# Linear attention with two group normalisations and a residual, sixteen images

A Trainium2 kernel in raw Bass, and a series of changes to it. Each change is traced through the code, then its result is given.

The kernel treats sixteen images as eight pairs, each pair filling 128 partitions with two images of 64 channels. A software pipeline runs over the pairs: `at(j, u, lag)` turns a step into a pair p and a slot r, and many buffers hold two slots that alternate with r. PE computes keys, values, queries, context, folded weights and outputs into PSUM; ACT does the affine maps and exponentials; DVE does maxima, statistics and `finish`; GpSimd does low parts, key sums and second-norm coefficients; SP loads, stacks and stores. Each engine runs its own list, partly in a `Fori` loop through `run_pipeline`, with hand-ordered tails on PE and DVE. Counting semaphores, normally raised once per pair and awaited at p + 1 for data or at p - 1 for a free slot, order the engines.

## The inputs

The reference program's inputs, by name, type and shape:

~~~text
x: float32 [16, 64, 16, 16]
L0_conv_gn1_w: float32 [64]
L0_conv_gn1_b: float32 [64]
L0_conv_qkv_w: float32 [384, 64]
L0_conv_qkv_b: float32 [384]
L0_conv_out_w: float32 [64, 128]
L0_conv_out_b: float32 [64]
L0_conv_gn2_w: float32 [64]
L0_conv_gn2_b: float32 [64]
~~~

## The kernel

This version passes the check below.

~~~python
import numpy as np
import concourse.bass as bass
import concourse.mybir as mybir
from contextlib import ExitStack
F32 = mybir.dt.float32
F32R = mybir.dt.float32r
ALU = mybir.AluOpType
ACT = mybir.ActivationFunctionType
AX = mybir.AxisListType
IMAGES, CHANNELS, SIDE = 16, 64, 16
PIX = SIDE * SIDE
HEADS, DIM = 8, 16
HIDDEN = HEADS * DIM
PAIRS = IMAGES // 2
P = 2 * CHANNELS
CHUNKS = PIX // 128
BLOCKS = 2 * CHUNKS
GROUPS = 32
GROUP_CH = CHANNELS // GROUPS
EPS = 1e-5
QSCALE = DIM ** -0.5
GROUPED = ((0, 1), (1, 3), (3, 5), (5, 8))
DIRECT = 2
DMA = 16
GN1_W, GN1_B, OUT_B, GN2_W, GN2_B, PARAMS = range(6)
CENTER, AVG_IMAGE, HEAD_MASK, MATRICES = range(4)
def attention_kernel(nc, x, params, weights, b_qkv, matrices, out):
    ctx = ExitStack()
    with ctx:
        def sb(name, shape, dt=F32):
            return ctx.enter_context(nc.sbuf_tensor(name, shape, dt))
        def sem(name):
            return ctx.enter_context(nc.semaphore(name))
        x_sb = sb("x_sb", [P, PAIRS, PIX])
        par_avg = sb("par_avg", [P, PARAMS + P])
        par, avg_group = par_avg[:, 0:PARAMS], par_avg[:, PARAMS:PARAMS + P]
        mats = sb("mats", [P, MATRICES, P])
        w_all = sb("w_all", [P, 3 * HIDDEN + CHANNELS])
        w_f, wo_sb = w_all[:, 0:3 * HIDDEN], w_all[:, 3 * HIDDEN:]
        w_hi = sb("w_hi", [P, 3 * HIDDEN], F32R)
        w_lo = sb("w_lo", [P, 3 * HIDDEN], F32R)
        brow = sb("brow", [P, 3 * HIDDEN])
        bsplit = sb("bsplit", [P, 3 * HIDDEN], F32R)
        ones = sb("ones", [P, 512], F32R)
        xstat = sb("xstat", [P, PAIRS, 6])
        xmv = sb("xmv", [P, PAIRS, 2])
        dev = sb("dev", [P, PAIRS])
        dev2 = sb("dev2", [P, PAIRS])
        gvar = sb("gvar", [P, PAIRS])
        pow_in = sb("pow_in", [P, PAIRS, 2])
        rstd = sb("rstd", [P, PAIRS, 2])
        minus_half = sb("minus_half", [P, 2 * PAIRS])
        coef_a = sb("coef_a", [P, PAIRS])
        mean_a = sb("mean_a", [P, PAIRS])
        coef_b = sb("coef_b", [P, PAIRS])
        coef_p = sb("coef_p", [P, PAIRS])
        mean_r = sb("mean_r", [P, PAIRS])
        rest0 = sb("rest0", [P, PAIRS])
        xn = sb("xn", [P, 2, PIX])
        split = sb("split", [P, 2, 2, PIX], F32R)
        xt = sb("xt", [P, 2, 2, PIX], F32R)
        kmx = sb("kmx", [128, BLOCKS * HEADS])
        ek = sb("ek", [128, 2, BLOCKS * HIDDEN])
        tree = sb("tree", [128, BLOCKS * HEADS, 8])
        tree2 = sb("tree2", [128, BLOCKS * HEADS, 4])
        tree3 = sb("tree3", [128, BLOCKS * HEADS, 2])
        ks = sb("ks", [128, 2, BLOCKS * HEADS])
        rks = sb("rks", [128, BLOCKS * HEADS])
        vs = sb("vs", [128, 2, BLOCKS * HIDDEN])
        nqmax = sb("nqmax", [HIDDEN, 2, 2])
        eq = sb("eq", [HIDDEN, 2, 2, PIX])
        qs = sb("qs", [HIDDEN, 2, 2])
        rq = sb("rq", [HIDDEN, 2, 2])
        ctxm = sb("ctxm", [HIDDEN, 2, HIDDEN])
        fold = sb("fold", [HIDDEN, 2, 2, CHANNELS])
        ostat = sb("ostat", [P, 6])
        omv = sb("omv", [P, 2, 2])
        cdev = sb("cdev", [P, 2])
        msq = sb("msq", [P, 2])
        ve = sb("ve", [P, 2])
        orstd = sb("orstd", [P, 2])
        obc = sb("obc", [P, 1])
        tm = sb("tm", [P, 2])
        coef_q = sb("coef_q", [P, 2])
        coef_r = sb("coef_r", [P, 2])
        tt = sb("tt", [P, 2, PIX])
        res = sb("res", [P, 2, PIX])
        def bank(name, shape):
            return ctx.enter_context(nc.psum_tensor(name, shape, F32))
        kv_ps = [bank(f"kv_ps{u}", [128, BLOCKS, 2, HEADS, DIM]) for u in range(2)]
        q_ps = bank("q_ps", [128, 2, PIX])
        c_ps = bank("c_ps", [128, 512])
        o_ps = [bank(f"o_ps{u}", [128, 512]) for u in range(2)]
        MEAN, VAR = PIX, PIX + 1
        ctx_ps = c_ps[:, 0:2 * HIDDEN]
        fold_ps = c_ps[:, 2 * HIDDEN:2 * HIDDEN + 2 * CHANNELS]
        gavg_banks = (o_ps[0], o_ps[1]) * 2
        x_in = [sem(f"x_in{n}") for n in range(len(GROUPED))]
        par_in, mats_in, w_in, b_in = (sem(n) for n in ("par_in", "mats_in", "w_in", "b_in"))
        b_zero = sem("b_zero")
        ones_ready = sem("ones_ready")
        w_step = sem("w_step")
        w_ready = sem("w_ready")
        b_step = sem("b_step")
        b_ready = sem("b_ready")
        obc_done, obc_ready = sem("obc_done"), sem("obc_ready")
        xstat_ready, xmv_ready, gavg_done = sem("xstat_ready"), sem("xmv_ready"), sem("gavg_done")
        gn_step, pow_ready, rstd_ready = sem("gn_step"), sem("pow_ready"), sem("rstd_ready")
        coef_ready = sem("coef_ready")
        xn_ready, hi_ready, lo_ready = sem("xn_ready"), sem("hi_ready"), sem("lo_ready")
        xt_in = [sem(f"xt_in{u}") for u in range(2)]
        image1_done, kv_done, q_done = sem("image1_done"), sem("kv_done"), sem("q_done")
        kmax_ready, ksub_ready, kexp_ready = sem("kmax_ready"), sem("ksub_ready"), sem("kexp_ready")
        tree_step = sem("tree_step")
        ksum_ready, rks_ready, vs_ready = sem("ksum_ready"), sem("rks_ready"), sem("vs_ready")
        qmax_ready, qexp_ready, rq_ready = sem("qmax_ready"), sem("qexp_ready"), sem("rq_ready")
        ctx_done, ctxm_ready, fold_done, fold_ready = (
            sem("ctx_done"), sem("ctxm_ready"), sem("fold_done"), sem("fold_ready"))
        out_done, ostat_ready, omv_ready = sem("out_done"), sem("ostat_ready"), sem("omv_ready")
        cen_done, cdev_ready, msq_ready = sem("cen_done"), sem("cdev_ready"), sem("msq_ready")
        var_done, ve_ready, gn2_step, gn2_ready = (
            sem("var_done"), sem("ve_ready"), sem("gn2_step"), sem("gn2_ready"))
        tm_ready = sem("tm_ready")
        tt_ready, res_ready = sem("tt_ready"), sem("res_ready")
        stored = [sem(f"stored{u}") for u in range(2)]
        def at(j, u, lag):
            return 2 * j + u + lag, (u + lag) % 2, j + (u + lag) // 2
        def rows(image):
            return slice(image * CHANNELS, (image + 1) * CHANNELS)
        def there(p):
            return not isinstance(p, int) or 0 <= p < PAIRS
        def stacked(p):
            return not isinstance(p, int) or DIRECT <= p < PAIRS
        def wait(eng, semaphore, value):
            if not isinstance(value, int) or value > 0:
                eng.wait_ge(semaphore, value)
        def run_pipeline(eng, step, first, steady, last):
            a, b = steady if LOOPS else (last + 1, last + 1)
            for i in range(first, a):
                step(i // 2, i % 2)
            if b > a:
                with eng.Fori(a // 2, b // 2) as j:
                    for i in (a, a + 1):
                        step(j + (i // 2 - a // 2), i % 2)
            for i in range(b, last + 1):
                step(i // 2, i % 2)
        def group_of(p):
            return next(g for g, (a, b) in enumerate(GROUPED) if p < b) if isinstance(p, int) else len(GROUPED) - 1
        def of(tensor, p):
            return tensor[:, bass.ds(p, 1)]
        block = ctx.enter_context(nc.Block())
        @block.sync
        def _(sp):
            x_pair = x.rearrange("(p b) c n -> p (b c) n", b=2)
            o_pair = out.rearrange("(p b) c n -> p (b c) n", b=2)
            for n, (a, b) in enumerate(GROUPED):
                sp.dma_start(x_sb[:, a:b, :], x_pair[a:b].rearrange("p c n -> c p n")).then_inc(x_in[n], DMA)
            def stack(j, u):
                p, r, h = at(j, u, 2)
                if not stacked(p):
                    return
                wait(sp, hi_ready, p - 1)
                wait(sp, q_done, p - 1)
                for part in range(2):
                    if part:
                        wait(sp, lo_ready, p - 1)
                    for image in range(2):
                        sp.dma_start(xt[rows(part), r, image, :].bitcast(F32),
                                     split[rows(image), r, part, :].bitcast(F32)).then_inc(xt_in[r], DMA)
            def store(j, u):
                p, r, h = at(j, u, -3)
                if not there(p):
                    return
                wait(sp, res_ready, p + 1)
                sp.dma_start(o_pair[p], res[:, r, :]).then_inc(stored[r], DMA)
            def step(j, u):
                stack(j, u)
                store(j, u)
            run_pipeline(sp, step, 0, (4, 6), PAIRS + 2)
            for u in range(2):
                sp.wait_ge(stored[u], DMA * PAIRS // 2)
        @block.gpsimd
        def _(pool):
            nc.gpsimd.memset(brow[:], 0.0).then_inc(b_zero, 1)
            nc.gpsimd.memset(minus_half[:], -0.5)
            nc.gpsimd.memset(ones[:].bitcast(F32), 1.0).then_inc(ones_ready, 1)
            def group_rstd(g):
                a, b = GROUPED[g]
                pool.wait_ge(pow_ready, g + 1)
                nc.gpsimd.tensor_tensor(
                    rstd[:, a:b, :], pow_in[:, a:b, :],
                    minus_half[:, 2 * a:2 * b].rearrange("p (a t) -> p a t", t=2),
                    ALU.pow).then_inc(rstd_ready, 1)
            def low_part(j, u):
                p, r, h = at(j, u, 2)
                if not stacked(p):
                    return
                wait(pool, hi_ready, p - 1)
                nc.gpsimd.tensor_tensor(split[:, r, 1, :], xn[:, r, :], split[:, r, 0, :].bitcast(F32),
                                        ALU.subtract).then_inc(lo_ready, 1)
            def key_sums(j, u):
                p, r, h = at(j, u, 0)
                if not there(p) or (isinstance(p, int) and p == PAIRS - 1):
                    return
                wait(pool, kexp_ready, p + 1)
                wait(pool, tree_step, 3 * p)
                e = ek[:, r, :].rearrange("p (g d) -> p g d", d=DIM)
                nc.gpsimd.tensor_tensor(tree[:], e[:, :, 0:8], e[:, :, 8:16], ALU.add).then_inc(tree_step, 1)
                pool.wait_ge(tree_step, 3 * p + 1)
                nc.gpsimd.tensor_tensor(tree2[:], tree[:, :, 0:4], tree[:, :, 4:8],
                                        ALU.add).then_inc(tree_step, 1)
                pool.wait_ge(tree_step, 3 * p + 2)
                wait(pool, ksum_ready, p)
                nc.gpsimd.tensor_tensor(tree3[:], tree2[:, :, 0:2], tree2[:, :, 2:4],
                                        ALU.add).then_inc(tree_step, 1)
                pool.wait_ge(tree_step, 3 * p + 3)
                wait(pool, rks_ready, p - 1)
                nc.gpsimd.tensor_tensor(ks[:, r, :], tree3[:, :, 0], tree3[:, :, 1],
                                        ALU.add).then_inc(ksum_ready, 1)
            def gn2_coefficients(j, u):
                p, r, h = at(j, u, -3)
                if not there(p):
                    return
                wait(pool, ve_ready, p + 1)
                wait(pool, tm_ready, p + 1)
                wait(pool, tt_ready, p - 1)
                nc.gpsimd.tensor_tensor(orstd[:, r:r + 1], ve[:, r:r + 1], minus_half[:, 0:1],
                                        ALU.pow).then_inc(gn2_step, 1)
                pool.wait_ge(gn2_step, 2 * p + 1)
                nc.gpsimd.tensor_tensor(coef_q[:, r:r + 1], orstd[:, r:r + 1], par[:, GN2_W:GN2_W + 1],
                                        ALU.mult).then_inc(gn2_step, 1)
                pool.wait_ge(gn2_step, 2 * p + 2)
                nc.gpsimd.tensor_scalar(coef_r[:, r:r + 1], tm[:, r:r + 1], coef_q[:, r:r + 1],
                                        of(rest0, p), ALU.mult, ALU.add).then_inc(gn2_ready, 1)
            def step(j, u):
                low_part(j, u)
                gn2_coefficients(j, u)
                key_sums(j, u)
            pool.wait_ge(par_in, DMA)
            pool.wait_ge(ones_ready, 1)
            group_rstd(0)
            group_rstd(1)
            pool.wait_ge(w_step, 2)
            nc.gpsimd.tensor_tensor(w_lo[:], w_f, w_hi[:].bitcast(F32), ALU.subtract).then_inc(w_ready, 1)
            group_rstd(2)
            step(0, 0)
            group_rstd(3)
            run_pipeline(pool, step, 1, (4, 6), PAIRS + 2)
        @block.scalar
        def _(act):
            act.dma_start(par_avg[:], params).then_inc(par_in, DMA)
            act.dma_start(w_all[:], weights).then_inc(w_in, DMA)
            act.wait_ge(b_zero, 1)
            act.dma_start(brow[0:33:32, :], b_qkv).then_inc(b_in, DMA)
            act.dma_start(mats[:], matrices).then_inc(mats_in, DMA)
            act.preload_act_table(ACT.Exp)
            def split_weights():
                act.wait_ge(w_step, 1)
                nc.scalar.activation(w_hi[:], w_f[:], ACT.Copy).then_inc(w_step, 1)
            def affine(j, u):
                p, r, h = at(j, u, 3)
                if not there(p):
                    return
                wait(act, coef_ready, group_of(p) + 1)
                if stacked(p - 2):
                    wait(act, lo_ready, p - 3)
                else:
                    wait(act, q_done, p - 1)
                nc.scalar.activation(xn[:, r, :], x_sb[:, p, :], ACT.Identity, bias=of(coef_b, p),
                                     scale=of(coef_a, p)).then_inc(xn_ready, 1)
            def high_part(j, u):
                p, r, h = at(j, u, 3)
                if not stacked(p):
                    return
                wait(act, xn_ready, p + 1)
                wait(act, xt_in[r], 4 * DMA * (h - 1))
                nc.scalar.activation(split[:, r, 0, :], xn[:, r, :], ACT.Copy).then_inc(hi_ready, 1)
            def key_exp(j, u):
                p, r, h = at(j, u, 0)
                if not there(p):
                    return
                wait(act, ksub_ready, p + 1)
                nc.scalar.activation(ek[:, r, :], ek[:, r, :], ACT.Exp).then_inc(kexp_ready, 1)
            def query_exp(j, u):
                p, r, h = at(j, u, 0)
                if not there(p):
                    return
                wait(act, qmax_ready, p + 1)
                wait(act, out_done, p - 1)
                wait(act, rq_ready, p - 1)
                for image in range(2):
                    last = nc.scalar.activation(eq[:, r, image, :], q_ps[:, image, :], ACT.Exp,
                                                bias=nqmax[:, r, image:image + 1],
                                                accum_out=qs[:, r, image:image + 1])
                last.then_inc(qexp_ready, 1)
            def fold_copy(j, u):
                p, r, h = at(j, u, -1)
                if not there(p):
                    return
                wait(act, fold_done, p + 1)
                wait(act, rq_ready, p + 1)
                wait(act, out_done, p - 1)
                for image in range(2):
                    last = nc.scalar.activation(fold[:, r, image, :],
                                                fold_ps[:, image * CHANNELS:(image + 1) * CHANNELS],
                                                ACT.Copy, scale=rq[:, r, image:image + 1])
                last.then_inc(fold_ready, 1)
            def normalise(j, u):
                p, r, h = at(j, u, -3)
                if not there(p):
                    return
                wait(act, gn2_ready, p + 1)
                wait(act, res_ready, p - 1)
                nc.scalar.activation(tt[:, r, :], o_ps[r][:, 0:PIX], ACT.Identity,
                                     bias=coef_r[:, r:r + 1], scale=coef_q[:, r:r + 1]).then_inc(tt_ready, 1)
            def step(j, u):
                key_exp(j, u)
                normalise(j, u)
                affine(j, u)
                query_exp(j, u)
                fold_copy(j, u)
                high_part(j, u)
            affine(-2, 1)
            split_weights()
            affine(-1, 0)
            affine(-1, 1)
            high_part(-1, 1)
            key_exp(0, 0)
            query_exp(0, 0)
            affine(0, 0)
            high_part(0, 0)
            run_pipeline(act, step, 1, (4, 6), PAIRS + 2)
        @block.tensor
        def _(pe):
            def warm_up(count, bank=c_ps):
                to = bank[:] if bank is c_ps else bank[:, 0:2, :, :, :]
                for n in range(count):
                    nc.tensor.matmul(to, ones[:, 0:128], ones[:], start=True, stop=True, skip_group_check=True)
            def group_average(g):
                a, b = GROUPED[g]
                pe.wait_ge(xmv_ready, g + 1)
                wait(pe, coef_ready, g - 1)
                nc.tensor.matmul(gavg_banks[g][:, 0:2 * (b - a)], avg_group,
                                 xmv[:, a:b, :], start=True, stop=True).then_inc(gavg_done, 1)
            def keys_values(j, u):
                p, r, h = at(j, u, 1)
                if not stacked(p):
                    return
                wait(pe, xt_in[r], 4 * DMA * (h)   )
                wait(pe, vs_ready, p - 1)
                for image in range(2):
                    for chunk in range(CHUNKS):
                        nc.tensor.matmul(kv_ps[r][:, image * CHUNKS + chunk, :, :, :], ones[:, 0:128],
                                         bsplit[:, HIDDEN:3 * HIDDEN], start=(chunk == 0), stop=False,
                                         skip_group_check=True)
                    for chunk in range(CHUNKS):
                        pixels = xt[:, r, image, chunk * 128:(chunk + 1) * 128]
                        for w in (w_hi, w_lo):
                            ins = nc.tensor.matmul(kv_ps[r][:, image * CHUNKS + chunk, :, :, :], pixels,
                                                   w[:, HIDDEN:3 * HIDDEN], start=False,
                                                   stop=(chunk == CHUNKS - 1 and w is w_lo),
                                                   skip_group_check=True)
                ins.then_inc(kv_done, 1)
            def queries(j, u):
                p, r, h = at(j, u, 1)
                if not stacked(p):
                    return
                wait(pe, xt_in[r], 4 * DMA * (h)   )
                wait(pe, qexp_ready, p)
                nc.tensor.matmul(q_ps[:, :, :], bsplit[:, 0:HIDDEN],
                                 ones[:].rearrange("p (i n) -> p i n", i=2), start=True, stop=False,
                                 skip_group_check=True)
                for w in (w_hi, w_lo):
                    ins = nc.tensor.matmul(q_ps[:, :, :], w[:, 0:HIDDEN], xt[:, r, :, :], start=False,
                                           stop=(w is w_lo), skip_group_check=True)
                ins.then_inc(q_done, 1)
            def context(j, u):
                p, r, h = at(j, u, -1)
                if not there(p):
                    return
                wait(pe, vs_ready, p + 1)
                wait(pe, fold_ready, p)
                for blk in range(BLOCKS):
                    image, chunk = divmod(blk, CHUNKS)
                    cols = slice(blk * HIDDEN, (blk + 1) * HIDDEN)
                    ins = nc.tensor.matmul(ctx_ps[:, image * HIDDEN:(image + 1) * HIDDEN],
                                           vs[:, r, cols], ek[:, r, cols],
                                           start=(blk == 0), stop=(chunk == CHUNKS - 1), skip_group_check=True)
                ins.then_inc(ctx_done, 1)
            def folds(j, u):
                p, r, h = at(j, u, -1)
                if not there(p):
                    return
                wait(pe, ctxm_ready, p + 1)
                for image in range(2):
                    ins = nc.tensor.matmul(fold_ps[:, image * CHANNELS:(image + 1) * CHANNELS],
                                           ctxm[:, image, :], wo_sb[:], start=False, stop=True,
                                           skip_group_check=True)
                ins.then_inc(fold_done, 1)
            def outputs(j, u):
                p, r, h = at(j, u, -2)
                if not there(p):
                    return
                wait(pe, fold_ready, p + 1)
                wait(pe, tt_ready, p - 1)
                for image in range(2):
                    ins = nc.tensor.matmul(o_ps[r][image * CHANNELS:(image + 1) * CHANNELS, 0:PIX],
                                           fold[:, r, image, :], eq[:, r, image, :], start=True, stop=True)
                ins.then_inc(out_done, 1)
            def centre(j, u):
                p, r, h = at(j, u, -2)
                if not there(p):
                    return
                wait(pe, omv_ready, p + 1)
                nc.tensor.matmul(o_ps[r][:, MEAN:MEAN + 1], mats[:, CENTER, :], omv[:, r, 0:1],
                                 start=True, stop=True).then_inc(cen_done, 1)
            def variance(j, u):
                p, r, h = at(j, u, -3)
                if not there(p):
                    return
                wait(pe, msq_ready, p + 1)
                nc.tensor.matmul(o_ps[r][:, VAR:VAR + 1], mats[:, AVG_IMAGE, :], msq[:, r:r + 1],
                                 start=True, stop=True).then_inc(var_done, 1)
            def step(j, u):
                outputs(j, u)
                variance(j, u)
                context(j, u)
                keys_values(j, u)
                folds(j, u)
                centre(j, u)
                queries(j, u)
            def direct_keys_values(p):
                pe.wait_ge(xn_ready, p + 1)
                pe.wait_ge(w_step, 1)
                for image in (1, 0):
                    for chunk in range(CHUNKS):
                        ins = nc.tensor.matmul(kv_ps[p][:, image * CHUNKS + chunk, :, :, :],
                                               xn[rows(image), p, chunk * 128:(chunk + 1) * 128],
                                               w_f[rows(image), HIDDEN:3 * HIDDEN], start=(chunk == 0),
                                               stop=False, skip_group_check=True)
                    if image == 1:
                        ins.then_inc(image1_done, 1)
            def direct_bias(p):
                pe.wait_ge(b_ready, 1)
                for blk in range(BLOCKS):
                    if blk == CHUNKS:
                        pe.wait_ge(image1_done, 2 * p + 1)
                    ins = nc.tensor.matmul(kv_ps[p][:, blk, :, :, :], ones[:, 0:128],
                                           bsplit[:, HIDDEN:3 * HIDDEN], start=False,
                                           stop=(blk % CHUNKS == CHUNKS - 1), skip_group_check=True)
                ins.then_inc(kv_done, 1)
            def direct_queries_1(p):
                wait(pe, qexp_ready, p)
                nc.tensor.matmul(q_ps[:, 1, :], w_f[rows(1), 0:HIDDEN], xn[rows(1), p, :],
                                 start=True, stop=False, skip_group_check=True).then_inc(image1_done, 1)
            def direct_queries_0(p):
                pe.wait_ge(image1_done, 2 * p + 2)
                nc.tensor.matmul(q_ps[:, 0, :], w_f[rows(0), 0:HIDDEN], xn[rows(0), p, :],
                                 start=False, stop=False, skip_group_check=True)
                nc.tensor.matmul(q_ps[:, :, :], bsplit[:, 0:HIDDEN],
                                 ones[:].rearrange("p (i n) -> p i n", i=2), start=False, stop=True,
                                 skip_group_check=True).then_inc(q_done, 1)
            pe.wait_ge(ones_ready, 1)
            warm_up(WARM[0])
            pe.wait_ge(par_in, DMA)
            group_average(0)
            warm_up(WARM[1])
            group_average(1)
            warm_up(WARM[5])
            direct_keys_values(0)
            direct_queries_1(0)
            direct_bias(0)
            direct_queries_0(0)
            group_average(2)
            warm_up(WARM[2])
            direct_keys_values(1)
            direct_bias(1)
            warm_up(WARM[3])
            direct_queries_1(1)
            direct_queries_0(1)
            group_average(3)
            pe.wait_ge(mats_in, DMA)
            pe.wait_ge(coef_ready, 3)
            nc.tensor.matmul(o_ps[0][:, 0:1], mats[:, CENTER, :], par[:, OUT_B:OUT_B + 1],
                             start=True, stop=True).then_inc(obc_done, 1)
            warm_up(WARM[4])
            pe.wait_ge(w_ready, 1)
            step(0, 1)
            pe.wait_ge(coef_ready, len(GROUPED))
            pe.wait_ge(obc_ready, 1)
            run_pipeline(pe, step, 2, (3, 7), PAIRS - 2)
            outputs(3, 1)
            variance(3, 1)
            context(3, 1)
            warm_up(TAIL[0], kv_ps[0])
            folds(3, 1)
            centre(3, 1)
            warm_up(TAIL[1], kv_ps[0])
            context(4, 0)
            outputs(4, 0)
            variance(4, 0)
            warm_up(TAIL[2], kv_ps[0])
            centre(4, 0)
            folds(4, 0)
            warm_up(TAIL[3], kv_ps[0])
            variance(4, 1)
            outputs(4, 1)
            centre(4, 1)
            variance(5, 0)
        @block.vector
        def _(dve):
            def raw_stats(g, first, last):
                dve.wait_ge(x_in[g], DMA)
                for p in range(first, last):
                    nc.vector.bn_stats(xstat[:, p, :], x_sb[:, p, :]).then_inc(xstat_ready, 1)
            def channel_moments(g):
                a, b = GROUPED[g]
                for p in range(a, b):
                    dve.wait_ge(xstat_ready, p + 1)
                    ins = nc.vector.bn_aggr(xmv[:, p, :], xstat[:, p, :])
                ins.then_inc(xmv_ready, 1)
            def group_variance(g):
                a, b = GROUPED[g]
                avg = gavg_banks[g][:, 0:2 * (b - a)].rearrange("p (a t) -> p a t", t=2)
                s = GN_STEPS * g
                dve.wait_ge(gavg_done, g + 1)
                nc.vector.tensor_tensor(dev[:, a:b], xmv[:, a:b, 0], avg[:, :, 0],
                                        ALU.subtract).then_inc(gn_step, 1)
                dve.wait_ge(gn_step, s + 1)
                nc.vector.tensor_tensor(dev2[:, a:b], dev[:, a:b], dev[:, a:b], ALU.mult).then_inc(gn_step, 1)
                dve.wait_ge(gn_step, s + 2)
                nc.vector.tensor_tensor(gvar[:, a:b], dev2[:, a:b], avg[:, :, 1], ALU.add).then_inc(gn_step, 1)
                dve.wait_ge(gn_step, s + 3)
                nc.vector.tensor_scalar(pow_in[:, a:b, 0], gvar[:, a:b], EPS, None, ALU.add)
                nc.vector.tensor_scalar(pow_in[:, a:b, 1], gvar[:, a:b], 1.0 + EPS, EPS * EPS,
                                        ALU.mult, ALU.add).then_inc(pow_ready, 1)
            def group_coefficients(g):
                a, b = GROUPED[g]
                avg = gavg_banks[g][:, 0:2 * (b - a)].rearrange("p (a t) -> p a t", t=2)
                s = GN_STEPS * g
                dve.wait_ge(rstd_ready, g + 1)
                dve.wait_ge(par_in, DMA)
                nc.vector.tensor_scalar(coef_a[:, a:b], rstd[:, a:b, 1], par[:, GN1_W:GN1_W + 1], None,
                                        ALU.mult).then_inc(gn_step, 1)
                nc.vector.tensor_scalar(coef_p[:, a:b], rstd[:, a:b, 0], 1.0, None, ALU.add)
                nc.vector.tensor_tensor(mean_r[:, a:b], rstd[:, a:b, 0], avg[:, :, 0],
                                        ALU.mult).then_inc(gn_step, 1)
                dve.wait_ge(gn_step, s + 5)
                nc.vector.tensor_tensor(mean_a[:, a:b], coef_a[:, a:b], avg[:, :, 0],
                                        ALU.mult).then_inc(gn_step, 1)
                nc.vector.tensor_scalar(rest0[:, a:b], mean_r[:, a:b], -1.0, par[:, GN2_B:GN2_B + 1],
                                        ALU.mult, ALU.add)
                dve.wait_ge(gn_step, s + 6)
                nc.vector.tensor_scalar(coef_b[:, a:b], mean_a[:, a:b], -1.0, par[:, GN1_B:GN1_B + 1],
                                        ALU.mult, ALU.add).then_inc(coef_ready, 1)
            def prepare_weights():
                dve.wait_ge(w_in, DMA)
                nc.vector.tensor_scalar(w_f[:, 0:HIDDEN], w_f[:, 0:HIDDEN], QSCALE, None,
                                        ALU.mult).then_inc(w_step, 1)
            def scale_bias():
                dve.wait_ge(b_in, DMA)
                nc.vector.tensor_scalar(brow[:, 0:HIDDEN], brow[:, 0:HIDDEN], QSCALE, None,
                                        ALU.mult).then_inc(b_step, 1)
            def bias_high():
                dve.wait_ge(b_step, 1)
                nc.vector.tensor_copy(bsplit[:], brow[:]).then_inc(b_step, 1)
            def bias_low():
                dve.wait_ge(b_step, 2)
                nc.vector.tensor_tensor(bsplit[32:33, :], brow[32:33, :], bsplit[32:33, :].bitcast(F32),
                                        ALU.subtract).then_inc(b_ready, 1)
            def keys_of(r):
                return kv_ps[r][:, :, 0, :, :]
            def values_of(r):
                return kv_ps[r][:, :, 1, :, :]
            def per_head(t):
                return t.rearrange("p (b g d) -> p b g d", b=BLOCKS, g=HEADS)
            def spread(t):
                return t.rearrange("p (b g) -> p b g", b=BLOCKS).unsqueeze(3).broadcast_to(
                    [128, BLOCKS, HEADS, DIM])
            def key_max(j, u):
                p, r, h = at(j, u, 0)
                if not there(p):
                    return
                wait(dve, kv_done, p + 1)
                wait(dve, ksub_ready, p)
                nc.vector.tensor_reduce(kmx[:], keys_of(r), AX.X, ALU.max).then_inc(kmax_ready, 1)
            def key_shift(j, u):
                p, r, h = at(j, u, 0)
                if not there(p):
                    return
                wait(dve, kmax_ready, p + 1)
                wait(dve, ctx_done, p - 1)
                nc.vector.tensor_tensor(per_head(ek[:, r, :]), keys_of(r), spread(kmx[:]),
                                        ALU.subtract).then_inc(ksub_ready, 1)
            def query_max(j, u):
                p, r, h = at(j, u, 0)
                if not there(p):
                    return
                wait(dve, q_done, p + 1)
                nc.vector.tensor_reduce(nqmax[:, r, :], q_ps[:, :, :], AX.X, ALU.max,
                                        negate=True).then_inc(qmax_ready, 1)
            def key_norm(j, u):
                p, r, h = at(j, u, -1)
                if not there(p):
                    return
                wait(dve, ksum_ready, p + 1)
                wait(dve, vs_ready, p)
                nc.vector.reciprocal(rks[:], ks[:, r, :]).then_inc(rks_ready, 1)
            def last_key_sums():
                p = PAIRS - 1
                dve.wait_ge(kexp_ready, p + 1)
                dve.wait_ge(rks_ready, p - 1)
                nc.vector.tensor_reduce(ks[:, p % 2, :], ek[:, p % 2, :].rearrange("p (g d) -> p g d", d=DIM),
                                        AX.X, ALU.add).then_inc(ksum_ready, 1)
            def scale_values(j, u):
                p, r, h = at(j, u, -1)
                if not there(p):
                    return
                wait(dve, rks_ready, p + 1)
                wait(dve, ctx_done, p - 1)
                nc.vector.tensor_tensor(per_head(vs[:, r, :]), values_of(r), spread(rks[:]),
                                        ALU.mult).then_inc(vs_ready, 1)
            def mask_context(j, u):
                p, r, h = at(j, u, -1)
                if not there(p):
                    return
                wait(dve, qexp_ready, p + 1)
                wait(dve, fold_ready, p - 1)
                nc.vector.reciprocal(rq[:, r, :], qs[:, r, :]).then_inc(rq_ready, 1)
                wait(dve, ctx_done, p + 1)
                wait(dve, fold_done, p)
                nc.vector.tensor_tensor(ctxm[:], ctx_ps.rearrange("p (i d) -> p i d", i=2),
                                        mats[:, HEAD_MASK, :].unsqueeze(1).broadcast_to([P, 2, HIDDEN]),
                                        ALU.mult).then_inc(ctxm_ready, 1)
            def output_stats(j, u):
                p, r, h = at(j, u, -2)
                if not there(p):
                    return
                wait(dve, out_done, p + 1)
                wait(dve, omv_ready, p)
                nc.vector.bn_stats(ostat[:], o_ps[r][:, 0:PIX]).then_inc(ostat_ready, 1)
            def output_moments_waits(j, u):
                p, r, h = at(j, u, -2)
                if not there(p):
                    return
                wait(dve, ostat_ready, p + 1)
                wait(dve, tm_ready, p - 1)
            def output_moments(j, u):
                p, r, h = at(j, u, -2)
                if not there(p):
                    return
                nc.vector.bn_aggr(omv[:, r, :], ostat[:]).then_inc(omv_ready, 1)
            def deviation(j, u):
                p, r, h = at(j, u, -3)
                if not there(p):
                    return
                wait(dve, obc_ready, 1)
                wait(dve, cen_done, p + 1)
                nc.vector.tensor_tensor(cdev[:, r:r + 1], o_ps[r][:, MEAN:MEAN + 1], obc[:],
                                        ALU.add).then_inc(cdev_ready, 1)
            def squared_deviation(j, u):
                p, r, h = at(j, u, -3)
                if not there(p):
                    return
                wait(dve, cdev_ready, p + 1)
                nc.vector.scalar_tensor_tensor(out=msq[:, r:r + 1], in0=cdev[:, r:r + 1],
                                               scalar=cdev[:, r:r + 1], in1=omv[:, r, 1:2],
                                               op0=ALU.mult, op1=ALU.add).then_inc(msq_ready, 1)
                nc.vector.tensor_tensor(tm[:, r:r + 1], cdev[:, r:r + 1], omv[:, r, 0:1],
                                        ALU.subtract).then_inc(tm_ready, 1)
            def variance_eps(j, u):
                p, r, h = at(j, u, -3)
                if not there(p):
                    return
                wait(dve, var_done, p + 1)
                nc.vector.tensor_scalar(ve[:, r:r + 1], o_ps[r][:, VAR:VAR + 1], EPS, None, ALU.add).then_inc(ve_ready, 1)
            def finish(j, u):
                p, r, h = at(j, u, -3)
                if not there(p):
                    return
                wait(dve, tt_ready, p + 1)
                wait(dve, stored[r], DMA * h)
                nc.vector.scalar_tensor_tensor(out=res[:, r, :], in0=x_sb[:, p, :], scalar=of(coef_p, p),
                                               in1=tt[:, r, :], op0=ALU.mult,
                                               op1=ALU.add).then_inc(res_ready, 1)
            def step(j, u):
                key_max(j, u)
                deviation(j, u)
                key_norm(j, u)
                squared_deviation(j, u)
                scale_values(j, u)
                variance_eps(j, u)
                key_shift(j, u)
                query_max(j, u)
                mask_context(j, u)
                output_stats(j, u)
                output_moments_waits(j, u)
                finish(j, u)
                output_moments(j, u)
            raw_stats(0, 0, 1)
            channel_moments(0)
            group_variance(0)
            prepare_weights()
            raw_stats(1, 1, 3)
            channel_moments(1)
            group_coefficients(0)
            group_variance(1)
            scale_bias()
            bias_high()
            bias_low()
            group_coefficients(1)
            raw_stats(2, 3, 5)
            channel_moments(2)
            key_max(0, 0)
            group_variance(2)
            key_shift(0, 0)
            query_max(0, 0)
            group_coefficients(2)
            raw_stats(3, 5, 8)
            channel_moments(3)
            key_max(0, 1)
            key_norm(0, 1)
            group_variance(3)
            scale_values(0, 1)
            key_shift(0, 1)
            query_max(0, 1)
            dve.wait_ge(obc_done, 1)
            nc.vector.tensor_copy(obc[:], o_ps[0][:, 0:1]).then_inc(obc_ready, 1)
            mask_context(0, 1)
            group_coefficients(3)
            run_pipeline(dve, step, 2, (3, 7), PAIRS - 2)
            key_max(3, 1)
            deviation(3, 1)
            key_norm(3, 1)
            squared_deviation(3, 1)
            scale_values(3, 1)
            variance_eps(3, 1)
            key_shift(3, 1)
            query_max(3, 1)
            mask_context(3, 1)
            last_key_sums()
            output_stats(3, 1)
            key_norm(4, 0)
            output_moments_waits(3, 1)
            scale_values(4, 0)
            output_moments(3, 1)
            finish(3, 1)
            deviation(4, 0)
            output_stats(4, 0)
            squared_deviation(4, 0)
            output_moments_waits(4, 0)
            output_moments(4, 0)
            mask_context(4, 0)
            variance_eps(4, 0)
            deviation(4, 1)
            squared_deviation(4, 1)
            finish(4, 0)
            variance_eps(4, 1)
            output_stats(4, 1)
            output_moments_waits(4, 1)
            output_moments(4, 1)
            deviation(5, 0)
            squared_deviation(5, 0)
            finish(4, 1)
            variance_eps(5, 0)
            finish(5, 0)
GN_STEPS = 6
LOOPS = True
TAIL = (3, 3, 3, 3)
WARM = (5, 6, 2, 2, 4, 2)
def kernel(**inputs):
    import concourse.bacc as bacc
    from concourse.bass_utils import run_bass_kernel_spmd
    arr = {k: np.ascontiguousarray(v) for k, v in inputs.items()}
    names = ("gn1_w", "gn1_b", "out_b", "gn2_w", "gn2_b")
    params = np.stack([np.concatenate([arr["L0_conv_" + n]] * 2) for n in names], axis=1)
    c = np.arange(P)
    group = (c[:, None] // GROUP_CH == c[None, :] // GROUP_CH) / GROUP_CH
    image = (c[:, None] // CHANNELS == c[None, :] // CHANNELS) / CHANNELS
    heads = c[:, None] // DIM == c[None, :] // DIM
    matrices = np.stack([np.eye(P) - image, image, heads], axis=1).astype(np.float32)
    data = {
        "x": arr["x"].reshape(IMAGES, CHANNELS, PIX),
        "params": np.concatenate([params, group.astype(np.float32)], axis=1),
        "weights": np.concatenate([np.concatenate([arr["L0_conv_qkv_w"].T] * 2), arr["L0_conv_out_w"].T], axis=1),
        "b_qkv": np.stack([arr["L0_conv_qkv_b"]] * 2),
        "matrices": matrices,
    }
    nc = bacc.Bacc("TRN2", target_bir_lowering=False, num_devices=1)
    args = [nc.dram_tensor(n + "_dram", a.shape, mybir.dt.from_np(a.dtype), kind="ExternalInput").ap()
            for n, a in data.items()]
    out = nc.dram_tensor("out_dram", (IMAGES, CHANNELS, PIX), F32, kind="ExternalOutput").ap()
    attention_kernel(nc, *args, out)
    r = run_bass_kernel_spmd(nc, [{n + "_dram": a for n, a in data.items()}], core_ids=[0])
    return r.results[0]["out_dram"].reshape(IMAGES, CHANNELS, SIDE, SIDE)
~~~

## The check

Each version is built for the chip and then run in the instruction-level simulator with its race detector on. The run must end, and the outputs must be finite and agree with the reference within bounds. A version can fail by a data race (a PSUM bank conflict among them), a semaphore race, a deadlock, NaN or inf, wrong values, a read of memory that it has not written, or a refusal by the build. The simulator fills memory that was never written with NaN and refuses most reads of bytes that still belong to an earlier tile.

## Change 1, to the kernel above

~~~diff
--- before.py
+++ after.py
@@ -643,8 +643,8 @@
                 p, r, h = at(j, u, -2)
                 if not there(p):
                     return
+                wait(dve, tm_ready, p - 1)
                 wait(dve, ostat_ready, p + 1)
-                wait(dve, tm_ready, p - 1)
             def output_moments(j, u):
                 p, r, h = at(j, u, -2)
                 if not there(p):
@@ -666,8 +666,9 @@
                 nc.vector.scalar_tensor_tensor(out=msq[:, r:r + 1], in0=cdev[:, r:r + 1],
                                                scalar=cdev[:, r:r + 1], in1=omv[:, r, 1:2],
                                                op0=ALU.mult, op1=ALU.add).then_inc(msq_ready, 1)
-                nc.vector.tensor_tensor(tm[:, r:r + 1], cdev[:, r:r + 1], omv[:, r, 0:1],
-                                        ALU.subtract).then_inc(tm_ready, 1)
+                nc.vector.scalar_tensor_tensor(out=tm[:, r:r + 1], in0=cdev[:, r:r + 1],
+                                               scalar=omv[:, r, 0:1], in1=par[:, GN2_W:GN2_W + 1],
+                                               op0=ALU.subtract, op1=ALU.mult).then_inc(tm_ready, 1)
             def variance_eps(j, u):
                 p, r, h = at(j, u, -3)
                 if not there(p):
~~~

The change swaps the two waits in `output_moments_waits` and computes `tm` as the difference of `cdev` and the mean in `omv`, multiplied by the `GN2_W` column of `par`. Two things are to be checked: whether both waits still precede the `bn_aggr` that rewrites `omv[:, r, :]`, and whether the GN2 weight enters `coef_r` exactly once, given how `gn2_coefficients` combines `tm` and `coef_q`.

`output_moments_waits` and `output_moments` take the same pair, and every list calls the first before the second. Both waits are DVE waits with no instruction between them: `tm_ready` p - 1 covers the readers of pair p - 2 in that slot, and `ostat_ready` p + 1 covers the new statistics. In either order both are met before `bn_aggr` rewrites `omv[:, r, :]`, so this place holds.

`gn2_coefficients` forms `coef_q` as `orstd` times `par[:, GN2_W:GN2_W + 1]`; call it s·w. It then forms `coef_r` as `tm` times `coef_q` plus `rest0`, and `normalise` computes the output o times `coef_q` plus `coef_r`. The new `tm` is (cdev - mean)·w, so the shift becomes (cdev - mean)·s·w² while o is scaled by s·w.

Group normalisation needs both scaled by the same s·w. For w = 0.5 the output is scaled by s/2 and the shift by s/4. Each channel is off by the constant (cdev - mean)·s·w·(w - 1). `gn2_w` is an input that need not be 1, so the weight is applied twice to the shift and the values are finite but wrong.

Verdict: it gives wrong values.

Result: the version gave wrong values.

~~~text
output 0 (16, 64, 16, 16): relative error 1.544e-01 (under 2e-2 is asked for); farthest at (2, 8, 3, 10): 3.7714948654174805 for 1.6625611782073975
~~~

## Change 2, to the kernel above

This one passes the check and is taken as given; some later changes start from it.

~~~diff
--- before.py
+++ after.py
@@ -643,8 +643,8 @@
                 p, r, h = at(j, u, -2)
                 if not there(p):
                     return
+                wait(dve, tm_ready, p - 1)
                 wait(dve, ostat_ready, p + 1)
-                wait(dve, tm_ready, p - 1)
             def output_moments(j, u):
                 p, r, h = at(j, u, -2)
                 if not there(p):
@@ -674,6 +674,13 @@
                     return
                 wait(dve, var_done, p + 1)
                 nc.vector.tensor_scalar(ve[:, r:r + 1], o_ps[r][:, VAR:VAR + 1], EPS, None, ALU.add).then_inc(ve_ready, 1)
+            def finish_waits(j, u):
+                p, r, h = at(j, u, -3)
+                if not there(p):
+                    return
+                wait(dve, tt_ready, p + 1)
+                wait(dve, gn2_ready, p + 1)
+                wait(dve, stored[r], DMA * h)
             def finish(j, u):
                 p, r, h = at(j, u, -3)
                 if not there(p):
~~~

## Change 3, on top of change 2

~~~diff
--- before.py
+++ after.py
@@ -82,8 +82,8 @@
         obc = sb("obc", [P, 1])
         tm = sb("tm", [P, 2])
         coef_q = sb("coef_q", [P, 2])
-        coef_r = sb("coef_r", [P, 2])
         tt = sb("tt", [P, 2, PIX])
+        skip = sb("skip", [P, 2, PIX])
         res = sb("res", [P, 2, PIX])
         def bank(name, shape):
             return ctx.enter_context(nc.psum_tensor(name, shape, F32))
@@ -217,24 +217,20 @@
                 wait(pool, rks_ready, p - 1)
                 nc.gpsimd.tensor_tensor(ks[:, r, :], tree3[:, :, 0], tree3[:, :, 1],
                                         ALU.add).then_inc(ksum_ready, 1)
-            def gn2_coefficients(j, u):
+            def gn2_scale(j, u):
                 p, r, h = at(j, u, -3)
                 if not there(p):
                     return
                 wait(pool, ve_ready, p + 1)
-                wait(pool, tm_ready, p + 1)
-                wait(pool, tt_ready, p - 1)
+                wait(pool, res_ready, p - 1)
                 nc.gpsimd.tensor_tensor(orstd[:, r:r + 1], ve[:, r:r + 1], minus_half[:, 0:1],
                                         ALU.pow).then_inc(gn2_step, 1)
-                pool.wait_ge(gn2_step, 2 * p + 1)
+                pool.wait_ge(gn2_step, p + 1)
                 nc.gpsimd.tensor_tensor(coef_q[:, r:r + 1], orstd[:, r:r + 1], par[:, GN2_W:GN2_W + 1],
-                                        ALU.mult).then_inc(gn2_step, 1)
-                pool.wait_ge(gn2_step, 2 * p + 2)
-                nc.gpsimd.tensor_scalar(coef_r[:, r:r + 1], tm[:, r:r + 1], coef_q[:, r:r + 1],
-                                        of(rest0, p), ALU.mult, ALU.add).then_inc(gn2_ready, 1)
+                                        ALU.mult).then_inc(gn2_ready, 1)
             def step(j, u):
                 low_part(j, u)
-                gn2_coefficients(j, u)
+                gn2_scale(j, u)
                 key_sums(j, u)
             pool.wait_ge(par_in, DMA)
             pool.wait_ge(ones_ready, 1)
@@ -305,17 +301,27 @@
                                                 fold_ps[:, image * CHANNELS:(image + 1) * CHANNELS],
                                                 ACT.Copy, scale=rq[:, r, image:image + 1])
                 last.then_inc(fold_ready, 1)
-            def normalise(j, u):
-                p, r, h = at(j, u, -3)
-                if not there(p):
-                    return
-                wait(act, gn2_ready, p + 1)
+            def residual(j, u):
+                p, r, h = at(j, u, -3)
+                if not there(p):
+                    return
+                wait(act, coef_ready, group_of(p) + 1)
+                wait(act, res_ready, p - 1)
+                nc.scalar.activation(skip[:, r, :], x_sb[:, p, :], ACT.Identity, bias=of(rest0, p),
+                                     scale=of(coef_p, p))
+            def shift_output(j, u):
+                p, r, h = at(j, u, -3)
+                if not there(p):
+                    return
+                wait(act, ve_ready, p + 1)
+                wait(act, tm_ready, p + 1)
                 wait(act, res_ready, p - 1)
                 nc.scalar.activation(tt[:, r, :], o_ps[r][:, 0:PIX], ACT.Identity,
-                                     bias=coef_r[:, r:r + 1], scale=coef_q[:, r:r + 1]).then_inc(tt_ready, 1)
+                                     bias=tm[:, r:r + 1]).then_inc(tt_ready, 1)
             def step(j, u):
+                residual(j, u)
+                shift_output(j, u)
                 key_exp(j, u)
-                normalise(j, u)
                 affine(j, u)
                 query_exp(j, u)
                 fold_copy(j, u)
@@ -329,7 +335,14 @@
             query_exp(0, 0)
             affine(0, 0)
             high_part(0, 0)
-            run_pipeline(act, step, 1, (4, 6), PAIRS + 2)
+            run_pipeline(act, step, 1, (4, 6), PAIRS - 1)
+            residual(4, 0)
+            residual(4, 1)
+            fold_copy(4, 0)
+            shift_output(4, 0)
+            shift_output(4, 1)
+            residual(5, 0)
+            shift_output(5, 0)
         @block.tensor
         def _(pe):
             def warm_up(count, bank=c_ps):
@@ -422,8 +435,8 @@
                 nc.tensor.matmul(o_ps[r][:, VAR:VAR + 1], mats[:, AVG_IMAGE, :], msq[:, r:r + 1],
                                  start=True, stop=True).then_inc(var_done, 1)
             def step(j, u):
+                variance(j, u)
                 outputs(j, u)
-                variance(j, u)
                 context(j, u)
                 keys_values(j, u)
                 folds(j, u)
@@ -492,17 +505,13 @@
             outputs(3, 1)
             variance(3, 1)
             context(3, 1)
-            warm_up(TAIL[0], kv_ps[0])
             folds(3, 1)
+            outputs(4, 0)
+            context(4, 0)
             centre(3, 1)
-            warm_up(TAIL[1], kv_ps[0])
-            context(4, 0)
-            outputs(4, 0)
-            variance(4, 0)
-            warm_up(TAIL[2], kv_ps[0])
             centre(4, 0)
             folds(4, 0)
-            warm_up(TAIL[3], kv_ps[0])
+            variance(4, 0)
             variance(4, 1)
             outputs(4, 1)
             centre(4, 1)
@@ -685,10 +694,8 @@
                 p, r, h = at(j, u, -3)
                 if not there(p):
                     return
-                wait(dve, tt_ready, p + 1)
-                wait(dve, stored[r], DMA * h)
-                nc.vector.scalar_tensor_tensor(out=res[:, r, :], in0=x_sb[:, p, :], scalar=of(coef_p, p),
-                                               in1=tt[:, r, :], op0=ALU.mult,
+                nc.vector.scalar_tensor_tensor(out=res[:, r, :], in0=tt[:, r, :], scalar=coef_q[:, r:r + 1],
+                                               in1=skip[:, r, :], op0=ALU.mult,
                                                op1=ALU.add).then_inc(res_ready, 1)
             def step(j, u):
                 key_max(j, u)
@@ -766,14 +773,17 @@
             output_stats(4, 1)
             output_moments_waits(4, 1)
             output_moments(4, 1)
+            finish_waits(4, 0)
+            finish(4, 0)
             deviation(5, 0)
             squared_deviation(5, 0)
+            finish_waits(4, 1)
             finish(4, 1)
             variance_eps(5, 0)
+            finish_waits(5, 0)
             finish(5, 0)
 GN_STEPS = 6
 LOOPS = True
-TAIL = (3, 3, 3, 3)
 WARM = (5, 6, 2, 2, 4, 2)
 def kernel(**inputs):
     import concourse.bacc as bacc
~~~

The change moves the residual and output shift to ScalarE through `skip` and `tt`, makes `finish` apply `coef_q`, takes the waits out of `finish`, and reorders the tails. Two things are to be checked: whether every `finish`, in `step` and in the tail, follows waits on `tt_ready`, `gn2_ready` and `stored[r]`, and whether `finish` raises `res_ready` exactly once per pair.

DVE's `step` calls `output_moments_waits(j, u)`, then `finish(j, u)`. `finish` now begins with its `scalar_tensor_tensor`, reading `tt[:, r, :]`, `coef_q` and `skip`, and `finish_waits` is called only in the tail, for (4, 0), (4, 1) and (5, 0). The first `finish` is pair 0, in step 3, the loop's first. ACT writes `tt[:, 0, :]` for that pair with `shift_output` in its own step 3.

By then DVE has waited for `qexp_ready` 3, the exponentials of pair 2, and through `out_done` 2 for `fold_copy` of pair 1. Both belong to ACT's step 2. The Trainium skill's page "Trainium Architecture — The Big Picture" says engines run in parallel and synchronise only through semaphores. Nothing therefore orders the write of `tt` before this read, which is a data race. `skip` and `coef_q` are read equally unordered in that instruction; `tt` is its first operand.

The tail also calls `finish(4, 0)` twice, so `res_ready` rises nine times for eight pairs and `store` of pair 6 could pass early. That lies after the loop, so the race on `tt` comes first.

Verdict: it fails with a data race.

Result: the version failed with a data race.

~~~text
RaceCondition: Single-core race (core 0)
READ(tt) without proper synchronization with prior op WRITE(tt) which is Activation instruction #30, but this READ is only synchronized with Activation instructions through #27.
Prior Instruction I-335 : ACT Activation wait:S[tm_ready]>=1 out=[dt.float32@tt_set:[[512, 128], [1, 256]]] in=[dt.float32@o_ps0_set:[[512, 128], [1, 256]], dt.float32@tm_set:[[2, 128], [1, 1]], 1, 0] func=ActivationFunctionType.Identity  update:S[tt_ready]++1
[cut]
~~~

## Change 4, on top of change 2

~~~diff
--- before.py
+++ after.py
@@ -82,8 +82,8 @@
         obc = sb("obc", [P, 1])
         tm = sb("tm", [P, 2])
         coef_q = sb("coef_q", [P, 2])
-        coef_r = sb("coef_r", [P, 2])
         tt = sb("tt", [P, 2, PIX])
+        skip = sb("skip", [P, 2, PIX])
         res = sb("res", [P, 2, PIX])
         def bank(name, shape):
             return ctx.enter_context(nc.psum_tensor(name, shape, F32))
@@ -217,24 +217,20 @@
                 wait(pool, rks_ready, p - 1)
                 nc.gpsimd.tensor_tensor(ks[:, r, :], tree3[:, :, 0], tree3[:, :, 1],
                                         ALU.add).then_inc(ksum_ready, 1)
-            def gn2_coefficients(j, u):
+            def gn2_scale(j, u):
                 p, r, h = at(j, u, -3)
                 if not there(p):
                     return
                 wait(pool, ve_ready, p + 1)
-                wait(pool, tm_ready, p + 1)
-                wait(pool, tt_ready, p - 1)
+                wait(pool, res_ready, p - 1)
                 nc.gpsimd.tensor_tensor(orstd[:, r:r + 1], ve[:, r:r + 1], minus_half[:, 0:1],
                                         ALU.pow).then_inc(gn2_step, 1)
-                pool.wait_ge(gn2_step, 2 * p + 1)
+                pool.wait_ge(gn2_step, p + 1)
                 nc.gpsimd.tensor_tensor(coef_q[:, r:r + 1], orstd[:, r:r + 1], par[:, GN2_W:GN2_W + 1],
-                                        ALU.mult).then_inc(gn2_step, 1)
-                pool.wait_ge(gn2_step, 2 * p + 2)
-                nc.gpsimd.tensor_scalar(coef_r[:, r:r + 1], tm[:, r:r + 1], coef_q[:, r:r + 1],
-                                        of(rest0, p), ALU.mult, ALU.add).then_inc(gn2_ready, 1)
+                                        ALU.mult).then_inc(gn2_ready, 1)
             def step(j, u):
                 low_part(j, u)
-                gn2_coefficients(j, u)
+                gn2_scale(j, u)
                 key_sums(j, u)
             pool.wait_ge(par_in, DMA)
             pool.wait_ge(ones_ready, 1)
@@ -305,17 +301,27 @@
                                                 fold_ps[:, image * CHANNELS:(image + 1) * CHANNELS],
                                                 ACT.Copy, scale=rq[:, r, image:image + 1])
                 last.then_inc(fold_ready, 1)
-            def normalise(j, u):
-                p, r, h = at(j, u, -3)
-                if not there(p):
-                    return
-                wait(act, gn2_ready, p + 1)
+            def residual(j, u):
+                p, r, h = at(j, u, -3)
+                if not there(p):
+                    return
+                wait(act, coef_ready, group_of(p) + 1)
+                wait(act, res_ready, p - 1)
+                nc.scalar.activation(skip[:, r, :], x_sb[:, p, :], ACT.Identity, bias=of(rest0, p),
+                                     scale=of(coef_p, p))
+            def shift_output(j, u):
+                p, r, h = at(j, u, -3)
+                if not there(p):
+                    return
+                wait(act, ve_ready, p + 1)
+                wait(act, tm_ready, p + 1)
                 wait(act, res_ready, p - 1)
                 nc.scalar.activation(tt[:, r, :], o_ps[r][:, 0:PIX], ACT.Identity,
-                                     bias=coef_r[:, r:r + 1], scale=coef_q[:, r:r + 1]).then_inc(tt_ready, 1)
+                                     bias=tm[:, r:r + 1]).then_inc(tt_ready, 1)
             def step(j, u):
+                residual(j, u)
+                shift_output(j, u)
                 key_exp(j, u)
-                normalise(j, u)
                 affine(j, u)
                 query_exp(j, u)
                 fold_copy(j, u)
@@ -329,7 +335,14 @@
             query_exp(0, 0)
             affine(0, 0)
             high_part(0, 0)
-            run_pipeline(act, step, 1, (4, 6), PAIRS + 2)
+            run_pipeline(act, step, 1, (4, 6), PAIRS - 1)
+            residual(4, 0)
+            residual(4, 1)
+            fold_copy(4, 0)
+            shift_output(4, 0)
+            shift_output(4, 1)
+            residual(5, 0)
+            shift_output(5, 0)
         @block.tensor
         def _(pe):
             def warm_up(count, bank=c_ps):
@@ -422,8 +435,8 @@
                 nc.tensor.matmul(o_ps[r][:, VAR:VAR + 1], mats[:, AVG_IMAGE, :], msq[:, r:r + 1],
                                  start=True, stop=True).then_inc(var_done, 1)
             def step(j, u):
+                variance(j, u)
                 outputs(j, u)
-                variance(j, u)
                 context(j, u)
                 keys_values(j, u)
                 folds(j, u)
@@ -492,17 +505,13 @@
             outputs(3, 1)
             variance(3, 1)
             context(3, 1)
-            warm_up(TAIL[0], kv_ps[0])
             folds(3, 1)
+            outputs(4, 0)
+            context(4, 0)
             centre(3, 1)
-            warm_up(TAIL[1], kv_ps[0])
-            context(4, 0)
-            outputs(4, 0)
-            variance(4, 0)
-            warm_up(TAIL[2], kv_ps[0])
             centre(4, 0)
             folds(4, 0)
-            warm_up(TAIL[3], kv_ps[0])
+            variance(4, 0)
             variance(4, 1)
             outputs(4, 1)
             centre(4, 1)
@@ -699,8 +708,9 @@
                 variance_eps(j, u)
                 key_shift(j, u)
                 query_max(j, u)
+                output_stats(j, u)
                 mask_context(j, u)
-                output_stats(j, u)
+                finish_waits(j, u)
                 output_moments_waits(j, u)
                 finish(j, u)
                 output_moments(j, u)
@@ -747,21 +757,21 @@
             mask_context(3, 1)
             last_key_sums()
             output_stats(3, 1)
+            output_moments_waits(3, 1)
             key_norm(4, 0)
-            output_moments_waits(3, 1)
+            output_moments(3, 1)
             scale_values(4, 0)
-            output_moments(3, 1)
-            finish(3, 1)
-            deviation(4, 0)
             output_stats(4, 0)
-            squared_deviation(4, 0)
             output_moments_waits(4, 0)
             output_moments(4, 0)
+            finish_waits(3, 1)
+            finish(3, 1)
             mask_context(4, 0)
+            deviation(4, 0)
+            deviation(4, 1)
+            squared_deviation(4, 0)
+            squared_deviation(4, 1)
             variance_eps(4, 0)
-            deviation(4, 1)
-            squared_deviation(4, 1)
-            finish(4, 0)
             variance_eps(4, 1)
             output_stats(4, 1)
             output_moments_waits(4, 1)
~~~

The change computes a residual and the output shift on ScalarE, leaves `finish` as it was, calls `finish_waits` in the vector `step`, and reorders the tails. Two things are to be checked: whether `finish` runs once for every pair, so `res_ready` reaches the counts `store` and `shift_output` await, and whether each tail `finish` is preceded by its `finish_waits`.

DVE's loop covers steps 3 to 6, so `step` runs `finish` for pairs 0 to 3. The tail keeps `finish(3, 1)`, `finish(4, 1)` and `finish(5, 0)`, pairs 4, 6 and 7, and the diff deletes `finish(4, 0)`, pair 5. `res_ready` ends at 7, and `store` of pair 7 waits for 8.

The tail calls `finish_waits(3, 1)` only, so DVE's last wait on `gn2_ready` is for 5, pair 4. The printed `finish` keeps its old operands and its waits on `tt_ready` and `stored[r]`. Pool's `gn2_scale` for pair 5 reads `ve[:, 1:2]`, and `variance_eps(5, 0)`, pair 7, rewrites that column after a wait on `var_done`. The `tt_ready` 7 of `finish(4, 1)` comes from `shift_output`, whose `ve_ready`, `tm_ready` and `res_ready` are all raised by DVE. No wait reaches Pool's read for pair 5, so the write races with it.

The missing `res_ready` would also leave the last store waiting for ever, and `finish` applies no `coef_q`. Those faults show only at the end; the rewrite of `ve` is issued before that.

Verdict: it fails with a data race.

Result: the version failed with a data race.

~~~text
RaceCondition: Single-core race (core 0)
WRITE(ve) without proper synchronization with prior op READ(ve) which is Pool instruction #58, but this WRITE is only synchronized with Pool instructions through #57.
Prior Instruction I-257 :  PL TensorTensor wait:S[res_ready]>=4 out=[dt.float32@orstd_set+1:[[2, 128], [1, 1]]] in=[dt.float32@ve_set+1:[[2, 128], [1, 1]], dt.float32@minus_half_set:[[16, 128], [1, 1]]] op=AluOpType.pow  update:S[gn2_step]++1
Current Instruction I-1133 : DVE TensorScalarPtr wait:S[var_done]>=8 out=[dt.float32@ve_set+1:[[2, 128], [1, 1]]] in=[dt.float32@o_ps1_set+257:[[512, 128], [1, 1]], 0.00001] op0=AluOpType.add reverse0=False op1=AluOpType.bypass reverse1=False apply_transpose=False is_tensor_scalar_addr=False is_scalar_tensor_tensor=False is_tensor_tensor_scan=False negate_second_output=False  update:S[ve_ready]++1
~~~

## Change 5, to the kernel above

~~~diff
--- before.py
+++ after.py
@@ -492,18 +492,15 @@
             outputs(3, 1)
             variance(3, 1)
             context(3, 1)
-            warm_up(TAIL[0], kv_ps[0])
             folds(3, 1)
+            outputs(4, 0)
+            context(4, 0)
             centre(3, 1)
-            warm_up(TAIL[1], kv_ps[0])
-            context(4, 0)
-            outputs(4, 0)
-            variance(4, 0)
-            warm_up(TAIL[2], kv_ps[0])
             centre(4, 0)
             folds(4, 0)
-            warm_up(TAIL[3], kv_ps[0])
+            variance(4, 0)
             variance(4, 1)
+            pe.wait_ge(tt_ready, PAIRS - 2)
             outputs(4, 1)
             centre(4, 1)
             variance(5, 0)
@@ -644,7 +641,6 @@
                 if not there(p):
                     return
                 wait(dve, ostat_ready, p + 1)
-                wait(dve, tm_ready, p - 1)
             def output_moments(j, u):
                 p, r, h = at(j, u, -2)
                 if not there(p):
~~~

The change drops the tail warm-up matmuls, reorders the PE tail, adds a PE wait on `tt_ready`, and removes the `tm_ready` wait from `output_moments_waits`. Two things are to be checked: whether the reads of `omv[:, r, :]` by `squared_deviation` two pairs earlier are ordered before `output_moments` overwrites it, and whether the PE tail's order and the unchanged DVE tail's order leave no circular wait.

`bn_aggr` for pair p follows `ostat_ready` p + 1, raised by `output_stats`, which waits for `out_done` p + 1. PE's `outputs` for that pair waits for `tt_ready` p - 1, raised by `normalise` of pair p - 2 after `gn2_ready` p - 1. `gn2_coefficients` of pair p - 2 waits for `tm_ready` p - 1, which is raised by the second instruction of `squared_deviation`; the first is covered by `var_done` in `variance_eps`. The chain runs through the remaining waits, so both reads of `omv[:, r, :]` finish before it is rewritten.

In the PE tail `outputs(4, 0)` needs `fold_ready` 7 and `tt_ready` 5, both from ACT's step 7. `centre(3, 1)` needs `omv_ready` 6, and its `cen_done` 6 frees DVE's `deviation(4, 0)`. With `out_done` 7 already due, DVE reaches `output_moments(4, 0)` for `centre(4, 0)` and `mask_context(4, 0)` for `folds(4, 0)`. `variance(4, 0)` frees `variance_eps(4, 0)`, then `squared_deviation(4, 1)` frees `variance(4, 1)`. The added `tt_ready` 6 is the count `outputs(4, 1)` itself awaits, from `normalise` of pair 5. No circle closes.

Verdict: it passes the check.

Result: the version passed the check.
